# A change to a kernel

A Trainium2 kernel in raw Bass. Each change is traced through the code before it is run; then its result is given, and at the end why.

## The kernel

This version passes the check below. Parts that the changes do not touch are left out, as marked.

~~~python
from contextlib import ExitStack
import concourse.bass as bass
from concourse import mybir
ALU = mybir.AluOpType
ACT = mybir.ActivationFunctionType
AX = mybir.AxisListType
F32 = mybir.dt.float32
BF16 = mybir.dt.bfloat16
I32 = mybir.dt.int32
P = 128
B, T, D = 4, 1024, 128
N = B * T
HEADS, HD = 16, 8
GH = 4
GPB = HEADS // GH
GROUPS = B * GPB
BLK = T // P
PARTS = 3
COMBOS = PARTS * PARTS
KROWS = COMBOS * HD
MROW = 96
# ... lines 22 to 24 left out
UNIT = 512
UPT = UNIT // P
ds = bass.ds
class Mem:
    def __init__(self, nc, ctx, stage):
        self.nc, self.ctx, self.stage, self.sems = nc, ctx, stage, []
    def sb(self, name, shape, dt=F32):
        return self.ctx.enter_context(self.nc.sbuf_tensor(f"{self.stage}_{name}", shape, dt))
    def ps(self, name, shape, dt=F32):
        return self.ctx.enter_context(self.nc.psum_tensor(f"{self.stage}_{name}", shape, dt))
    def sem(self, name):
        self.sems.append(self.ctx.enter_context(self.nc.semaphore(f"{self.stage}_{name}")))
        return self.sems[-1]
# ... lines 38 to 43 left out
    def pair(self, name):
        return [self.sem(f"{name}{k}") for k in range(2)]
class Turns:
    def __init__(self, eng, name, strides, room=4, first=0):
        self.eng = eng
        self.kept = {s: eng.alloc_register(f"{name}_turn_x{s}") for s in strides}
        self.scratch = [eng.alloc_register(f"{name}_value{n}") for n in range(room)]
        self.held = {}
        for s, r in self.kept.items():
            eng.reg_mov(r, s * first)
    def step(self):
        self.held = {}
        for s, r in self.kept.items():
            self.eng.reg_add(r, r, s)
    def at(self, stride, c):
        if c == 0:
            return self.kept[stride]
        if (stride, c) in self.held:
            return self.held[stride, c]
        if len(self.held) == len(self.scratch):
            r = self.held.pop(next(iter(self.held)))
        else:
            r = self.scratch[len(self.held)]
        self.held[stride, c] = r
        self.eng.reg_add(r, self.kept[stride], c)
        return r
class Linear:
    def __init__(self, turns, i, a=1, b=0):
        self.turns, self.i, self.a, self.b = turns, i, a, b
    def __mul__(self, n):
        return Linear(self.turns, self.i, self.a * n, self.b * n)
    def __add__(self, n):
        return Linear(self.turns, self.i, self.a, self.b + n)
    def __sub__(self, n):
        return self + -n
def now(v):
    return v.turns.at(v.a, v.b) if isinstance(v, Linear) else v
def constants(nc, m, dram):
    c = {}
    c["ident"] = m.sb("ident", [P, P])
    c["identb"] = m.sb("identb", [P, P], BF16)
    c["mask_rows"] = m.sb("mask_rows", [P, P], BF16)
    c["mask_cols"] = m.sb("mask_cols", [P, P], BF16)
# ... lines 87 to 89 left out
    filled, made, zero_stored = m.sem("filled"), m.sem("made"), m.sem("zero_stored")
    with nc.Block() as block:
        @block.gpsimd
        def _(pool):
# ... lines 94 to 97 left out
            nc.gpsimd.affine_select(out=c["ident"][:], in_=c["ident"][:], compare_op=ALU.not_equal, fill=1.0,
                                    base=0, pattern=[[-1, P]], channel_multiplier=1).then_inc(made, 1)
            nc.gpsimd.affine_select(out=c["identb"][:], in_=c["identb"][:], compare_op=ALU.not_equal, fill=1.0,
                                    base=0, pattern=[[-1, P]], channel_multiplier=1).then_inc(made, 1)
            nc.gpsimd.affine_select(out=c["mask_rows"][:], in_=c["mask_rows"][:], compare_op=ALU.is_ge, fill=MINUS,
                                    base=0, pattern=[[-1, P]], channel_multiplier=1).then_inc(made, 1)
            nc.gpsimd.affine_select(out=c["mask_cols"][:], in_=c["mask_cols"][:], compare_op=ALU.is_ge, fill=MINUS,
                                    base=0, pattern=[[1, P]], channel_multiplier=-1).then_inc(made, 1)
            nc.gpsimd.affine_select(out=c["strict"][:], in_=c["strict"][:], compare_op=ALU.is_gt, fill=0.0,
                                    base=0, pattern=[[0, GH], [1, P]], channel_multiplier=-1).then_inc(made, 1)
            heads = c["same_head"][:].rearrange("p (g h d) -> p g h d", g=GPB, d=HD)
            for d in range(HD):
                nc.gpsimd.affine_select(out=heads, in_=heads, compare_op=ALU.not_equal, fill=1.0, base=-GH * d,
                                        pattern=[[-GH * HD, GPB], [-1, GH], [0, HD]], channel_multiplier=1).then_inc(made, 1)
# ... lines 112 to 118 left out
def project(nc, dram, c, a):
    with ExitStack() as ctx:
# ... lines 121 to 134 left out
        vp = [m.sb(f"vp{k}", [P, UPT, HEADS, HD + 1]) for k in range(2)]
# ... lines 136 to 143 left out
        bias_ready, ones_ready = m.sem("bias_ready"), m.sem("ones_ready")
        veps_ready, passed = m.pair("veps"), m.sem("passed")
# ... lines 146 to 155 left out
        with nc.Block() as block:
# ... lines 157 to 190 left out
            def _(dve):
# ... lines 192 to 216 left out
                def normalise(i, k):
# ... lines 218 to 221 left out
                    for j in range(UPT):
                        nc.vector.tensor_scalar(xn[k][:, j, :], x[k][:, j, :], mv[k][:, j, 0:1], rstd[k][:, j:j + 1],
                                                ALU.subtract, ALU.mult).then_inc(xn_ready[k], 1)
                def split_first(i, k):
# ... lines 226 to 235 left out
                    nc.vector.tensor_tensor(r[k][:], f[k][:], parts[k][:, :, 0, :], ALU.subtract).then_inc(rest1[k], 1)
# ... lines 237 to 239 left out
                with dve.Fori(0, B - 1) as i:
# ... lines 241 to 248 left out
            def _(pe):
                pe.wait_ge(w_loaded, 64)
                for j in range(3):
                    turned = nc.tensor.transpose(psw[:, j * P:(j + 1) * P], wrow[:, j, :], c["ident"][:])
                pe.wait_ge(w_ready, 3)
                for j in range(3):
                    turned = nc.tensor.matmul(psw[:, 3 * P + j:3 * P + j + 1],
                                              bperm[:, j, :],
                                              c["ident"][0:1, 0:1], start=True, stop=True)
                turned.then_inc(w_turned, 1)
                pe.wait_ge(w_ready, 7)
                with pe.Fori(0, B) as i:
                    for k in range(2):
                        pe.wait_ge(xn_ready[k], i * UPT + UPT)
                        pe.wait_ge(xT_ready[k], i)
                        for j in range(UPT):
                            turned = nc.tensor.transpose(psx[k][:, j * P:(j + 1) * P], xn[k][:, j, :], c["ident"][:])
                        turned.then_inc(xT_made[k], 1)
# ... lines 267 to 273 left out
            def _(act):
                act.wait_ge(bias_ready, 3)
                act.wait_ge(ones_ready, 3)
                def turned(i, k):
# ... lines 278 to 281 left out
                    nc.scalar.activation(vp[k][:, :, :, 0:HD].rearrange("p j h d -> p (j h) d"),
                                         xn[k][:].rearrange("p j (h d) -> p (j h) d", d=HD), ACT.Copy).then_inc(vp_ready[k], 1)
# ... lines 284 to 292 left out
                def second_part(i, k):
# ... lines 294 to 297 left out
                    act.dma_start(dram["fT"][:, :, (ds(i * T + k * UNIT, UNIT) if not isinstance(i, int) else slice(i * T + k * UNIT, i * T + (k + 1) * UNIT))].rearrange("q p t -> p q t"),
                                  f[k][:, 2:4, :]).then_inc(f_stored[k], 16)
                turned(0, 0)
                features(0, 0)
                with act.Fori(0, B - 1) as i:
                    for k in range(2):
                        turned(*ahead(i, k))
                        features(*ahead(i, k))
                        second_part(i, k)
                turned(B - 1, 1)
                features(B - 1, 1)
                for k in range(2):
                    second_part(B - 1, k)
                for k in range(2):
                    act.wait_ge(f_stored[k], B * 16)
            @block.gpsimd
            def _(pool):
                for k in range(2):
                    nc.gpsimd.memset(vp[k][:], 1.0).then_inc(ones_ready, 1)
                nc.gpsimd.memset(power[:], -0.5).then_inc(ones_ready, 1)
                pool.wait_ge(ones_ready, 3)
                def rstd_of(i, k):
                    pool.wait_ge(mean[k], i * UPT + UPT)
                    if not isinstance(i, int) or i + k:
                        pool.wait_ge(rstd_ready[1 - k], i + k)
                    pool.wait_ge(xn_ready[k], i * UPT)
                    pool.sem_inc(passed, 1)
                    nc.gpsimd.tensor_scalar(veps[:], mv[k][:, :, 1], EPS, 1.0, ALU.add, ALU.mult).then_inc(veps_ready[k], 1)
                    pool.wait_ge(veps_ready[k], i + 1)
                    nc.gpsimd.tensor_tensor(rstd[k][:], veps[:], power[:], ALU.pow).then_inc(rstd_ready[k], 1)
                def split_last(i, k):
                    pool.wait_ge(part2[k], i + 1)
                    nc.gpsimd.tensor_tensor(parts[k][:, :, 2, :], r[k][:], parts[k][:, :, 1, :], ALU.subtract).then_inc(part3[k], 1)
                for k in range(2):
                    rstd_of(0, k)
                with pool.Fori(0, B - 1) as i:
                    for k in range(2):
                        rstd_of(i + 1, k)
                        split_last(i, k)
                for k in range(2):
                    split_last(B - 1, k)
# ... lines 339 to 609 stand in the diff
def memory(nc, dram, c, a):
    with ExitStack() as ctx:
        m = Mem(nc, ctx, "mem")
        wrow, wT, wpad = m.sb("wrow", [P, P]), m.sb("wT", [P, P]), m.sb("wpad", [P, GPB, P])
        brow, bias2 = m.sb("brow", [P, P]), m.sb("bias2", [P, P])
        qs = [m.sb(f"qs{k}", [KROWS, GH, T], BF16) for k in range(2)]
        ks = [m.sb(f"ks{k}", [KROWS, GH, T], BF16) for k in range(2)]
        yt, vs, e = m.sb("yt", [P, BLK, D]), m.sb("vs", [P, BLK, D]), m.sb("e", [P, BLK, D])
        kaT, qaT, ka = m.sb("kaT", [P, T]), m.sb("qaT", [P, T]), m.sb("ka", [P, BLK, P])
        yT = m.sb("yT", [P, T])
        x, xb, x1 = m.sb("x", [P, BLK, D]), m.sb("xb", [P, BLK, D]), m.sb("x1", [P, BLK, D])
        state = m.sb("state", [P, BLK, HEADS, 32])
        am = [m.sb(f"am{s}", [P, GH, P]) for s in range(2)]
        ymT = m.sb("ymT", [P, GPB, T])
        ps_t, ps_state, ps_p = m.ps("ps_t", [P, T]), m.ps("ps_state", [P, P]), m.ps("ps_p", [P, HALF, P])
        ps_a = [m.ps(f"ps_a{s}", [P, GH, P]) for s in range(2)]
        ps_y = [m.ps(f"ps_y{s}", [P, HALF, P]) for s in range(2)]
        w_loaded, w_turned, w_ready, w_spread, filled = (m.sem(n) for n in ("w_ld", "w_turned", "w_ready", "w_spread", "filled"))
        bias_ready = m.sem("bias_ready")
        y_loaded, v_loaded, ka_loaded, qa_loaded, x_loaded = (m.sem(n) for n in ("y_ld", "v_ld", "ka_ld", "qa_ld", "x_ld"))
        qs_loaded, ks_loaded = m.pair("qs_ld"), m.pair("ks_ld")
        e_ready, ka_turned, ka_ready, y_turned, yT_ready = (m.sem(n) for n in ("e_ready", "ka_turned", "ka_ready", "y_turned", "yT_ready"))
        state_done, state_ready = m.sem("state_done"), m.sem("state_ready")
        a_done, a_ready, y_done, ym_ready = (m.sem(n) for n in ("a_done", "a_ready", "y_done", "ym_ready"))
        p_done, xb_ready, x1_ready, x1_stored, passed = (m.sem(n) for n in ("p_done", "xb_ready", "x1_ready", "x1_st", "passed"))
        split = [dram["parts"][q * PARTS:(q + 1) * PARTS].rearrange("s b (g d h) t -> (b g) s d (h t)", g=GPB, h=GH) for q in (2, 3)]
        yar = dram["yar"].rearrange("(b g) (j p) n -> b g p j n", b=B, p=P)
        def load_stack(sp, i, hg):
            k = hg % 2
            sp.wait_ge(a_done, i * 32 + (hg - 1) * 8 if hg >= 2 else i * 32)
            for s in range(PARTS):
                at = s * PARTS * HD
                sp.dma_start(qs[k][at:at + PARTS * HD],
                             split[0][i * GPB + hg, s].unsqueeze(0).broadcast_to([PARTS, HD, GH * T])).then_inc(qs_loaded[k], 16)
                sp.dma_start(ks[k][at:at + PARTS * HD], split[1][i * GPB + hg]).then_inc(ks_loaded[k], 16)
        def products(i, hg, b):
            t, k = hg * BLK + b, hg % 2
            if b == 0:
                nc.tensor.wait_ge(qs_loaded[k], now(i * (2 * PARTS * 16) + (hg // 2 + 1) * PARTS * 16))
                nc.tensor.wait_ge(ks_loaded[k], now(i * (2 * PARTS * 16) + (hg // 2 + 1) * PARTS * 16))
            nc.tensor.wait_ge(a_ready, now(i * 32 + t - 1) if t else now(i * 32))
            for h in range(GH):
                done = nc.tensor.matmul(ps_a[t % 2][:, h, :], ks[k][:, h, b * P:(b + 1) * P], qs[k][:, h, b * P:(b + 1) * P],
                                        start=True, stop=True)
            done.then_inc(a_done, 1)
        def outputs(i, hg, b):
            t, half = hg * BLK + b, b // HALF
            out = ps_y[half][:, b % HALF, :]
            if b % HALF == 0:
                if hg:
                    nc.tensor.wait_ge(ym_ready, now(i * 8 + hg * 2 - 1 + half))
# ... lines 661 to 667 left out
            for h in range(GH):
                at = (hg * GH + h) * HD
                done = nc.tensor.matmul(out[32 * h:32 * h + HD], e[:, b, at:at + HD], am[t % 2][:, h, :], start=False, stop=True)
            done.then_inc(y_done, 1)
        def add_state(i, b):
# ... lines 673 to 676 left out
            nc.tensor.matmul(ps_state[:], ka[:, b, :], e[:, b, :], start=b == 0, stop=True,
                             skip_group_check=b > 0).then_inc(state_done, 1)
        with nc.Block() as block:
            @block.sync
            def _(sp):
                sp.dma_start(wrow[:], a["w_proj"]).then_inc(w_loaded, 16)
                sp.dma_start(brow[:], a["b_proj"].rearrange("(o n) -> o n", o=1).broadcast_to([P, P])).then_inc(w_loaded, 16)
                with sp.Fori(0, B) as i:
                    sp.wait_ge(ka_turned, i)
                    sp.dma_start(kaT[:], dram["fT"][1, :, ds(i * T, T)]).then_inc(ka_loaded, 16)
                    sp.wait_ge(e_ready, i)
                    sp.sem_inc(passed, 1)
                    sp.dma_start(vs[:], dram["xn"][ds(i * T + 1, T), :].rearrange("(j p) d -> p j d", p=P)).then_inc(v_loaded, 16)
                    sp.wait_ge(y_turned, i)
                    for g in range(GPB):
                        sp.dma_start(yt[:, :, g * GH * HD:(g + 1) * GH * HD], yar[i, g]).then_inc(y_loaded, 16)
                    sp.wait_ge(y_done, i * 32)
                    sp.sem_inc(passed, 1)
                    sp.dma_start(qaT[:], dram["fT"][0, :, ds(i * T, T)]).then_inc(qa_loaded, 16)
                    load_stack(sp, i, 0)
                    load_stack(sp, i, 1)
                    sp.wait_ge(xb_ready, i)
                    sp.dma_start(x[:], a["x"][ds(i * T, T), :].rearrange("(j p) d -> p j d", p=P)).then_inc(x_loaded, 16)
                    load_stack(sp, i, 2)
                    load_stack(sp, i, 3)
            @block.tensor
            def _(pe):
# ... lines 704 to 706 left out
                pe.wait_ge(filled, 2)
                turns = Turns(pe, "mem_pe", MEM_STRIDES)
                with pe.Fori(0, B) as turn:
                    i = Linear(turns, turn)
                    pe.wait_ge(ka_loaded, now(i * 16 + 16))
                    pe.wait_ge(yT_ready, now(i * 1))
                    for b in range(BLK):
# ... lines 714 to 716 left out
                    for t in range(GPB * BLK):
                        products(i, t // BLK, t % BLK)
                        if t < BLK - 1:
                            add_state(i, t)
                        if t == 0:
                            pe.wait_ge(y_loaded, now(i * 64 + 64))
                            for b in range(BLK):
                                done = nc.tensor.transpose(ps_t[:, b * P:(b + 1) * P], yt[:, b, :], c["ident"][:])
                            done.then_inc(y_turned, 1)
                        if t:
                            outputs(i, (t - 1) // BLK, (t - 1) % BLK)
# ... lines 728 to 730 left out
                    for half in range(2):
                        pe.wait_ge(ym_ready, now(i * 8 + 7 + half))
# ... lines 733 to 811 left out
EXPERTS, HIDDEN, TOP = 8, 256, 2
HC = HIDDEN // P
TILES_IN = N // P
SUB = 2
# ... lines 816 to 841 left out
def route(nc, dram, c, a, stage, src, w, w_loaded, count, choice, t):
    with ExitStack() as ctx:
# ... lines 844 to 846 left out
        ones, before = m.sb("ones", [P, P], BF16), m.sb("before", [P, P], BF16)
# ... lines 848 to 854 left out
        index, order = m.sb("index", [P, UPT, EXPERTS], mybir.dt.uint32), m.sb("order", [P, UPT, EXPERTS])
# ... lines 856 to 865 left out
        base = [m.sb(f"base{k}", [P, UPT, D]) for k in range(2)]
# ... lines 867 to 871 left out
        ps_o = m.ps("ps_o", [P, UPT, D])
        s_loaded, ready, passed, counted = m.sem("s_ld"), m.sem("ready"), m.sem("passed"), m.sem("counted")
# ... lines 874 to 1180 left out
def make_table(nc, dve, t, count, choice, step_dve, tabled):
# ... lines 1182 to 1215 left out
    for e in range(1, EXPERTS):
        did(nc.vector.tensor_scalar(moved[:], choice[:], float(e * REGION), jump[:, e:e + 1], ALU.is_ge, ALU.mult))
        last = choice if e == 1 else total
        did(nc.vector.tensor_tensor(total[:], last[:], moved[:], ALU.add))
    nc.vector.tensor_copy(result_row[:], total[:]).then_inc(tabled, 1)
def run_experts(nc, dram, c, stage, w, w_loaded, count, choice, t):
    with ExitStack() as ctx:
# ... lines 1223 to 1234 left out
        ps_o = m.ps("ps_o", [P, SUB, D])
        step, rows_stored = m.sem("step"), m.sem("rows_stored")
# ... lines 1237 to 1242 left out
        def rows_of(i, q):
            at = (i * AHEAD + q) * ROWS
            return slice(at, at + ROWS) if isinstance(i, int) else ds(at, ROWS)
# ... lines 1246 to 1367 left out
        base = [m.sb(f"base{k}", [P, UPT, D]) for k in range(2)]
        y = [m.sb(f"y{k}", [P, TOP, UPT, D]) for k in range(2)]
        half = m.sb("half", [P, UPT, D])
        out = [m.sb(f"out{k}", [P, UPT, D]) for k in range(2)]
        pos_loaded, gate_loaded, half_ready, out_ready, stored = (m.pair(n) for n in ("pos_ld", "gate_ld", "half", "out", "stored"))
        passed = m.sem("passed")
# ... lines 1374 to 1380 left out
                def loads(i, k):
                    sp.wait_ge(gathered[k], i * 128)
                    sp.dma_start(pos[k][:].rearrange("p n j -> p (n j)"), dram["pos"][unit_no(i, k)].rearrange("u p n -> (u p) n")).then_inc(pos_loaded[k], 16)
                    sp.wait_ge(out_ready[k], i * UPT)
                    sp.dma_start(gate[k][:].rearrange("p n j -> p (n j)"), dram["gate"][unit_no(i, k)].rearrange("u p n -> (u p) n")).then_inc(gate_loaded[k], 16)
                    sp.dma_start(base[k][:], unit_of(dram["base"], i, k)).then_inc(gate_loaded[k], 16)
# ... lines 1387 to 1437 left out
def routing_scratch(nc, m, dram, stages):
    for name, shape, dt in (("ex", (ROWS_EX, D), F32), ("ey", (TILES_EX * ROWS, D), F32), ("base", (N, D), F32),
                            ("pos", (2 * B, P, TOP * UPT), I32), ("gate", (2 * B, P, TOP * UPT), F32)):
        dram[name] = nc.dram_tensor(f"{name}_dram", shape, dt).ap()
# ... lines 1442 to 1444 left out
INNER, STATES, TAPS, DT_RANK = 256, 16, 4, 64
CH = INNER // P
BC = 2 * STATES
# ... lines 1448 to 1471 left out
        stack = [m.sb(f"stack{k}", [PARTS * BC, UNIT], BF16) for k in range(2)]
# ... lines 1473 to 1486 left out
        w_loaded, w_ready, filled, passed, a_ready = (m.sem(n) for n in ("w_ld", "w_ready", "filled", "passed", "a_ready"))
# ... lines 1488 to 1756 left out
        last = B - 1
# ... lines 1758 to 1866 left out
def build(nc, x, w_attn, b_attn, w_k2, b_k2, w_proj, b_proj, W_in, conv_w, conv_b, W_x, W_dt, b_dt, A_log, D_skip, W_out,
          sw1, sw2, sw3, ew1, ew2, ew3, rw, rb, y):
    rows = x.rearrange("b t d -> (b t) d")
    def scratch(name, shape, dt=F32):
        return nc.dram_tensor(name, shape, dt).ap()
# ... lines 1872 to 1892 left out
def kernel(**inputs):
# ... lines 1894 to 1899 left out
    for name in _INS:
        a = _np.ascontiguousarray(inputs[name])
        arrays[f"in_{name}_dram"] = a
        args.append(nc.dram_tensor(f"in_{name}_dram", a.shape, _mybir.dt.from_np(a.dtype), kind="ExternalInput").ap())
    for i, (shape, dtype) in enumerate(_OUTS):
        dt = _mybir.dt.from_np(_np.dtype(dtype))
        args.append(nc.dram_tensor(f"out_{i}_dram", shape, dt, kind="ExternalOutput").ap())
# ... lines 1907 to 1909 left out
~~~

## The check

Each version is built for the chip and then run in the instruction-level simulator with its race detector on. The run must end, and the outputs must be finite and agree with the reference within bounds. A version can fail by a data race, a semaphore race, a deadlock, NaN or inf, wrong values, a read of memory that it has not written, or a refusal by the build. The simulator fills memory that was never written with NaN and refuses most reads of bytes that still belong to an earlier tile.

## Change 1, to the kernel above

~~~diff
--- before.py
+++ after.py
@@ -339,271 +339,367 @@
         m.clear()
 QW = 512
 UNITS = [(0, j) for j in range(4)] + [(1, j) for j in range(8)]
-TILES = [(h, i) for h in range(GH) for i in range(BLK)]
-TPG = len(TILES) + 1
 UPG = len(UNITS)
-ROW_START = 5
-ROW_PACE = 34
-TURN_AT = 10
-STRIDES = sorted({1, 2, 16, 32, UPG, TPG, UPG * GH, PARTS * 16, PARTS * 16})
+STACKS = 4
+RING = 4
+SROWS = KROWS + PARTS
+def rows_of(u):
+    ch, j = UNITS[u]
+    at = max(j * P, ch * QW)
+    return at, (ch + 1) * QW - at
+def on_diagonal(u):
+    return rows_of(u)[0] == UNITS[u][1] * P
+def steps_of(u):
+    return [(u, (0, 1)), (u, (2, 3))] if rows_of(u)[1] > QW // 2 else [(u, (0, 1, 2, 3))]
+STEPS = [s for u in range(UPG) for s in steps_of(u)]
+SPG = len(STEPS)
+ENDS = [max(n for n, s in enumerate(STEPS) if s[0] == u) for u in range(UPG)]
+DIAGONALS = [u for u in range(UPG) if on_diagonal(u)]
+DPG = len(DIAGONALS)
+def row_tiles():
+    out = []
+    for half in range(2):
+        for blk in range(BLK):
+            w = min((blk + 1) * P - half * QW, QW)
+            if w <= 0:
+                continue
+            per = QW // w if QW // w < 3 else GH
+            out += [(blk, half, tuple(range(h, h + per)), w) for h in range(0, GH, per)]
+    return out
+ROWT = row_tiles()
+NROW = len(ROWT)
+TPG = NROW + 1
+PV_LAG = 3
+EARLY = 10
+ROW_STEPS = 12
+TURN_STEP = 13
+ATTN_STRIDES = sorted({4, 8, 16, 4 * TPG, 4 * SPG, 4 * UPG, 4 * DPG, 64})
+def rows_at(s):
+    late = NROW - EARLY
+    here, there = [], []
+    for n in range(EARLY, NROW):
+        if (n - EARLY) * ROW_STEPS // late == s:
+            here.append(n)
+    for n in range(EARLY):
+        if TURN_STEP + n * (SPG - TURN_STEP) // EARLY == s:
+            there.append(n)
+    return here, there
 def attention(nc, dram, c):
     with ExitStack() as ctx:
         m = Mem(nc, ctx, "attn")
-        qs = [m.sb(f"qs{k}", [P, GH, T], BF16) for k in range(2)]
-        ks = [m.sb(f"ks{k}", [P, GH, T], BF16) for k in range(2)]
+        qs = [m.sb(f"qs{k}", [SROWS, GH, T], BF16) for k in range(STACKS)]
+        ks = [m.sb(f"ks{k}", [SROWS, GH, T], BF16) for k in range(STACKS)]
+        ones = m.sb("ones", [PARTS, GH * T], BF16)
         vc = [m.sb(f"vc{k}", [P, BLK, GH * (HD + 1)]) for k in range(2)]
         vw = [m.sb(f"vw{k}", [P, BLK, GH, 32]) for k in range(2)]
-        nm = m.sb("nm", [P, GH * BLK])
+        nm = m.sb("nm", [P, GH, BLK])
+        nm1 = m.sb("nm1", [P, GH, BLK // 2])
         nrest = m.sb("nrest", [P, GH * BLK])
         nparts = m.sb("nparts", [P, PARTS, GH * BLK], BF16)
         nrows = m.sb("nrows", [PARTS * GH * BLK, P], BF16)
-        prob = [m.sb(f"prob{s}", [P, GH, QW]) for s in range(2)]
+        prob = [m.sb(f"prob{s}", [P, GH, QW]) for s in range(RING)]
         o = [m.sb(f"o{ch}", [P, QW]) for ch in range(2)]
         rec = [m.sb(f"rec{ch}", [P, UPT * GH]) for ch in range(2)]
         y = [m.sb(f"y{ch}", [P, UPT, GH, HD]) for ch in range(2)]
-        ps_rows = [m.ps(f"ps_rows{s}", [P, T]) for s in range(2)]
-        ps_cols = [m.ps(f"ps_cols{s}", [P, QW]) for s in range(2)]
+        ps_rows = [m.ps(f"ps_rows{s}", [P, QW]) for s in range(2)]
+        ps_cols = [m.ps(f"ps_cols{s}", [P, 2, QW]) for s in range(2)]
         ps_o = [m.ps(f"ps_o{ch}", [P, QW]) for ch in range(2)]
-        filled, passed = m.sem("filled"), m.sem("passed")
-        q_loaded, k_loaded, v_loaded, v_wide = (m.pair(n) for n in ("q_ld", "k_ld", "v_ld", "v_wide"))
-        rows_done, rows_free = m.pair("rows_done"), m.pair("rows_free")
-        split_a, split_b, split_c, split_d = (m.pair(n) for n in ("split_a", "split_b", "split_c", "split_d"))
-        max_stored = m.pair("max_st")
-        cols_done, prob_done, pv_done = m.pair("cols_done"), m.pair("prob_done"), m.pair("pv_done")
+        filled, passed, ones_ready, ones_stored = (m.sem(n) for n in ("filled", "passed", "ones_ready", "ones_st"))
+        q_loaded, k_loaded = ([m.sem(f"{n}{k}") for k in range(STACKS)] for n in ("q_ld", "k_ld"))
+        v_loaded, v_wide = m.pair("v_ld"), m.sem("v_wide")
+        rows_done, rows_free = m.sem("rows_done"), m.sem("rows_free")
+        joined, split_a, split_b, split_c, split_d = (m.sem(n) for n in ("joined", "split_a", "split_b", "split_c", "split_d"))
+        max_stored = m.sem("max_st")
+        cols_done, prob_done, masked, pv_done = (m.sem(n) for n in ("cols_done", "prob_done", "masked", "pv_done"))
         o_ready, turned, rec_ready, y_ready, y_stored = (m.pair(n) for n in ("o_ready", "turned", "rec", "y_ready", "y_st"))
         vp = dram["vp"].rearrange("(b j p) (g n) -> b g p j n", b=B, p=P, n=GH * (HD + 1))
         split = [dram["parts"][q * PARTS:(q + 1) * PARTS].rearrange("s b (g d h) t -> (b g) s d (h t)", g=GPB, h=GH) for q in range(2)]
         yar = dram["yar"].rearrange("g (c j p) n -> g c p j n", c=2, p=P)
-        def load(sp, i, k):
-            sp.wait_ge(cols_done[k], i * UPG * GH)
+        def load_stack(sp, g, k):
             for s in range(PARTS):
                 at = s * PARTS * HD
+                sp.dma_start(ks[k][at:at + PARTS * HD], split[1][g]).then_inc(k_loaded[k], 16)
                 sp.dma_start(qs[k][at:at + PARTS * HD],
-                             split[0][i * 2 + k, s].unsqueeze(0).broadcast_to([PARTS, HD, GH * T])).then_inc(q_loaded[k], 16)
-                sp.dma_start(ks[k][at:at + PARTS * HD], split[1][i * 2 + k]).then_inc(k_loaded[k], 16)
-            sp.wait_ge(v_wide[k], i)
-            sp.dma_start(vc[k][:], vp[i // 2, (i % 2) * 2 + k]).then_inc(v_loaded[k], 16)
-        def store_max(sp, i, k):
-            sp.wait_ge(rows_free[k], (i + 1) * TPG)
-            sp.dma_start(qs[k][MROW:MROW + PARTS].rearrange("s h (j t) -> s (h j) t", t=P), nrows[:]).then_inc(max_stored[k], 16)
-        def store_y(sp, i, k, ch):
-            sp.wait_ge(y_ready[ch], i * 2 + k + 1)
-            sp.dma_start(yar[i * 2 + k, ch], y[ch][:].rearrange("p j h d -> p j (h d)")).then_inc(y_stored[ch], 16)
-        def row_tile(i, k, n):
-            pe = nc.tensor
+                             split[0][g, s].unsqueeze(0).broadcast_to([PARTS, HD, GH * T])).then_inc(q_loaded[k], 16)
+        def store_max(sp, g, k):
+            sp.wait_ge(rows_free, now(g * TPG + TPG))
+            sp.dma_start(qs[k][KROWS:SROWS].rearrange("s h (j t) -> s (h j) t", t=P), nrows[:]).then_inc(max_stored, 16)
+        def store_y(sp, g, at, ch):
+            sp.wait_ge(y_ready[ch], now(g + 1))
+            sp.sem_inc(passed, 1)
+            sp.dma_start(yar[at, ch], y[ch][:].rearrange("p j h d -> p j (h d)")).then_inc(y_stored[ch], 16)
+        def row_tile(g, k, n, loads):
             if n == 0:
-                pe.wait_ge(q_loaded[k], now((i + 1) * PARTS * 16))
-                pe.wait_ge(k_loaded[k], now((i + 1) * PARTS * 16))
-                pe.wait_ge(rows_free[1 - k], now((i + k) * TPG))
-            if n >= 2:
-                pe.wait_ge(rows_free[k], now(i * TPG + n - 1))
-            h, blk = TILES[n]
-            out = ps_rows[n % 2]
-            for at in range(0, (blk + 1) * P, QW):
-                to = min(at + QW, (blk + 1) * P)
-                last = to == (blk + 1) * P
-                done = nc.tensor.matmul(out[:, at:to], qs[k][0:KROWS, h, blk * P:(blk + 1) * P], ks[k][0:KROWS, h, at:to],
-                                        start=True, stop=not last)
-            done = nc.tensor.matmul(out[:, blk * P:(blk + 1) * P], c["identb"][:], c["mask_rows"][:], start=False, stop=True)
-            done.then_inc(rows_done[k], 1)
-        def turn_max(i, k):
-            nc.tensor.wait_ge(split_d[k], now(i + 1))
-            nc.tensor.wait_ge(rows_free[k], now(i * TPG + TPG - 1))
-            nc.tensor.transpose(turned_max, nparts[:].rearrange("p s n -> p (s n)"), c["identb"][:]).then_inc(rows_done[k], 1)
-        def rows_of(ch, j):
-            at = max(j * P, ch * QW)
-            return at, (ch + 1) * QW - at
-        def col_tile(i, k, u, h):
+                nc.tensor.wait_ge(q_loaded[k], now(loads * (PARTS * 16)))
+                nc.tensor.wait_ge(k_loaded[k], now(loads * (PARTS * 16)))
+            if not isinstance(g, int) or g * TPG + n >= 2:
+                nc.tensor.wait_ge(rows_free, now(g * TPG + (n - 1)))
+            blk, half, heads, w = ROWT[n]
+            out = ps_rows[(k + n) % 2]
+            plain = blk * P >= half * QW + w
+            for x, h in enumerate(heads):
+                done = nc.tensor.matmul(out[:, x * w:(x + 1) * w], qs[k][0:KROWS, h, blk * P:(blk + 1) * P],
+                                        ks[k][0:KROWS, h, half * QW:half * QW + w], start=x == 0,
+                                        stop=plain, skip_group_check=True)
+            if not plain:
+                for x, h in enumerate(heads):
+                    done = nc.tensor.matmul(out[:, (x + 1) * w - P:(x + 1) * w], c["identb"][:], c["mask_rows"][:],
+                                            start=False, stop=True, skip_group_check=True)
+            done.then_inc(rows_done, 1)
+        def turn_max(g, k):
+            nc.tensor.wait_ge(split_d, now(g + 1))
+            nc.tensor.wait_ge(rows_free, now(g * TPG + (NROW - 1)))
+            nc.tensor.transpose(turned_max(k), nparts[:].rearrange("p s n -> p (s n)"), c["identb"][:]).then_inc(rows_done, 1)
+        def turned_max(k):
+            return ps_rows[(k + NROW) % 2][:].bitcast(BF16)[0:PARTS * GH * BLK, 0:P]
+        def col_step(g, k, s):
+            u, heads = STEPS[s]
+            j = UNITS[u][1]
+            at, w = rows_of(u)
+            if s == 0:
+                nc.tensor.wait_ge(max_stored, now(g * 16 + 16))
+            if not isinstance(g, int) or g * SPG + s >= 2:
+                nc.tensor.wait_ge(prob_done, now(g * SPG + (s - 1)))
+            out = ps_cols[s % 2][:].rearrange("p b (x q) -> p (b x) q", x=len(heads) // 2)
+            for x, h in enumerate(heads):
+                done = nc.tensor.matmul(out[:, x, 0:w], ks[k][:, h, j * P:(j + 1) * P], qs[k][:, h, at:at + w],
+                                        start=True, stop=True, skip_group_check=True)
+            done.then_inc(cols_done, 1)
+        def weighted(g, k, u):
             ch, j = UNITS[u]
-            at, w = rows_of(ch, j)
-            q = u * GH + h
-            if q == 0:
-                nc.tensor.wait_ge(max_stored[k], now((i + 1) * 16))
-                nc.tensor.wait_ge(prob_done[1 - k], now((i + k) * UPG * GH))
-            if q >= 2:
-                nc.tensor.wait_ge(prob_done[k], now(i * UPG * GH + q - 1))
-            diagonal = at == j * P
-            out = ps_cols[q % 2]
-            done = nc.tensor.matmul(out[:, 0:w], ks[k][0:MROW + PARTS, h, j * P:(j + 1) * P],
-                                    qs[k][0:MROW + PARTS, h, at:at + w], start=True, stop=not diagonal)
-            if diagonal:
-                done = nc.tensor.matmul(out[:, 0:P], c["identb"][:], c["mask_cols"][:], start=False, stop=True)
-            done.then_inc(cols_done[k], 1)
-        def weighted(i, k, u):
-            ch, j = UNITS[u]
-            at, w = rows_of(ch, j)
+            at, w = rows_of(u)
             if u == 0:
-                nc.tensor.wait_ge(v_wide[k], now(i + 1))
+                nc.tensor.wait_ge(v_wide, now(g + 1))
             if j == 0:
-                nc.tensor.wait_ge(y_ready[ch], now(i * 2 + k))
-            nc.tensor.wait_ge(prob_done[k], now(i * UPG * GH + (u + 1) * GH))
+                nc.tensor.wait_ge(y_ready[ch], now(g * 1))
+            if u in DIAGONALS:
+                nc.tensor.wait_ge(masked, now(g * DPG + (DIAGONALS.index(u) + 1)))
+            else:
+                nc.tensor.wait_ge(prob_done, now(g * SPG + (ENDS[u] + 1)))
             last = (ch, j + 1) not in UNITS
             for h in range(GH):
-                done = nc.tensor.matmul(ps_o[ch][32 * h:32 * h + 32, at - ch * QW:at - ch * QW + w], vw[k][:, j, h, :],
-                                        prob[u % 2][:, h, 0:w], start=j == 0, stop=last)
-            done.then_inc(pv_done[k], 1)
-        def turn(i, k, ch):
-            nc.tensor.wait_ge(o_ready[ch], now(i * 2 + k + 1))
+                done = nc.tensor.matmul(ps_o[ch][32 * h:32 * h + 32, at - ch * QW:at - ch * QW + w], vw[k % 2][:, j, h, :],
+                                        prob[u % RING][:, h, 0:w], start=j == 0, stop=last)
+            done.then_inc(pv_done, 1)
+        def turn_o(g, ch):
+            nc.tensor.wait_ge(o_ready[ch], now(g + 1))
             for b in range(UPT):
                 done = nc.tensor.transpose(ps_o[ch][:, b * P:(b + 1) * P], o[ch][:, b * P:(b + 1) * P], c["ident"][:])
             done.then_inc(turned[ch], 1)
-        def max_tile(i, k, n):
+        def max_tile(g, k, n):
             if n == 0:
-                nc.vector.wait_ge(split_d[1 - k], now(i + k))
-            nc.vector.wait_ge(rows_done[k], now(i * TPG + n + 1))
-            h, blk = TILES[n]
-            nc.vector.tensor_reduce(nm[:, n:n + 1], ps_rows[n % 2][:, 0:(blk + 1) * P], AX.X, ALU.max,
-                                    negate=True).then_inc(rows_free[k], 1)
-        def split_max(dve, i, k):
-            dve.wait_ge(rows_free[k], now(i * TPG + TPG - 1))
-            nc.vector.tensor_copy(nparts[:, 0, :], nm[:]).then_inc(split_a[k], 1)
-            dve.wait_ge(split_a[k], now(i + 1))
-            nc.vector.tensor_tensor(nrest[:], nm[:], nparts[:, 0, :], ALU.subtract).then_inc(split_b[k], 1)
-            dve.wait_ge(split_b[k], now(i + 1))
-            nc.vector.tensor_copy(nparts[:, 1, :], nrest[:]).then_inc(split_c[k], 1)
-            dve.wait_ge(split_c[k], now(i + 1))
-            nc.vector.tensor_tensor(nparts[:, 2, :], nrest[:], nparts[:, 1, :], ALU.subtract).then_inc(split_d[k], 1)
-        def keep_max(dve, i, k):
-            dve.wait_ge(rows_done[k], now((i + 1) * TPG))
-            dve.wait_ge(max_stored[1 - k], now((i + k) * 16))
-            nc.vector.tensor_copy(nrows[:], turned_max).then_inc(rows_free[k], 1)
-        def divide(dve, i, k, ch):
+                nc.vector.wait_ge(split_d, now(g * 1))
+            nc.vector.wait_ge(rows_done, now(g * TPG + (n + 1)))
+            blk, half, heads, w = ROWT[n]
+            to = nm[:, heads[0]:heads[-1] + 1, blk] if half == 0 else nm1[:, heads[0]:heads[-1] + 1, blk - BLK // 2]
+            nc.vector.tensor_reduce(to, ps_rows[(k + n) % 2][:, 0:len(heads) * w].rearrange("p (h w) -> p h w", w=w),
+                                    AX.X, ALU.max, negate=True).then_inc(rows_free, 1)
+        def split_max(dve, g):
+            flat = nm[:].rearrange("p h j -> p (h j)")
+            dve.wait_ge(rows_free, now(g * TPG + NROW))
+            nc.vector.tensor_tensor(nm[:, :, BLK // 2:], nm[:, :, BLK // 2:], nm1[:], ALU.min).then_inc(joined, 1)
+            dve.wait_ge(joined, now(g + 1))
+            nc.vector.tensor_copy(nparts[:, 0, :], flat).then_inc(split_a, 1)
+            dve.wait_ge(split_a, now(g + 1))
+            nc.vector.tensor_tensor(nrest[:], flat, nparts[:, 0, :], ALU.subtract).then_inc(split_b, 1)
+            dve.wait_ge(split_b, now(g + 1))
+            nc.vector.tensor_copy(nparts[:, 1, :], nrest[:]).then_inc(split_c, 1)
+            dve.wait_ge(split_c, now(g + 1))
+            nc.vector.tensor_tensor(nparts[:, 2, :], nrest[:], nparts[:, 1, :], ALU.subtract).then_inc(split_d, 1)
+        def keep_max(dve, g, k):
+            dve.wait_ge(rows_done, now(g * TPG + TPG))
+            dve.wait_ge(max_stored, now(g * 16))
+            nc.vector.tensor_copy(nrows[:], turned_max(k)).then_inc(rows_free, 1)
+        def divide(dve, g, ch):
             by_row = ps_o[ch][:].rearrange("p (n d) -> p n d", d=32)
-            dve.wait_ge(turned[ch], now(i * 2 + k + 1))
+            dve.wait_ge(turned[ch], now(g + 1))
             nc.vector.reciprocal(rec[ch][:], by_row[:, :, HD]).then_inc(rec_ready[ch], 1)
-            dve.wait_ge(rec_ready[ch], now(i * 2 + k + 1))
-            dve.wait_ge(y_stored[ch], now((i * 2 + k) * 16))
+            dve.wait_ge(rec_ready[ch], now(g + 1))
+            dve.wait_ge(y_stored[ch], now(g * 16))
             nc.vector.tensor_tensor(y[ch][:].rearrange("p j h d -> p (j h) d"), by_row[:, :, 0:HD],
                                     rec[ch][:].unsqueeze(2).broadcast_to([P, UPT * GH, HD]), ALU.mult).then_inc(y_ready[ch], 1)
-        def pe_group(i, k, more):
-            ni, nk = (i, 1) if k == 0 else (i + 1, 0)
-            n = 0
-            for u in range(UPG):
-                for h in range(GH):
-                    col_tile(i, k, u, h)
-                    q = u * GH + h
-                    while more and n < len(TILES) and n * ROW_PACE <= (q - ROW_START) * len(TILES):
-                        row_tile(ni, nk, n)
-                        n += 1
-                if u > 0:
-                    weighted(i, k, u - 1)
-                if u == 6:
-                    turn(i, k, 0)
-                if more and u == TURN_AT:
-                    turn_max(ni, nk)
-            weighted(i, k, UPG - 1)
-            turn(i, k, 1)
-        def dve_group(dve, i, k, more):
-            ni, nk = (i, 1) if k == 0 else (i + 1, 0)
-            n = 0
-            for u in range(UPG):
-                for h in range(GH):
-                    q = u * GH + h
-                    while more and n < len(TILES) and n * ROW_PACE <= (q - ROW_START) * len(TILES):
-                        max_tile(ni, nk, n)
-                        n += 1
-                        if n == len(TILES):
-                            split_max(dve, ni, nk)
-                if u == 6:
-                    divide(dve, i, k, 0)
-                if more and u == TURN_AT:
-                    keep_max(dve, ni, nk)
-            divide(dve, i, k, 1)
-        def act_group(act, i, k):
-            for u in range(UPG):
-                ch, j = UNITS[u]
-                w = rows_of(ch, j)[1]
-                if u < 2:
-                    act.wait_ge(pv_done[1 - k], now((i + k) * UPG))
-                else:
-                    act.wait_ge(pv_done[k], now(i * UPG + u - 1))
-                for h in range(GH):
-                    act.wait_ge(cols_done[k], now(i * UPG * GH + u * GH + h + 1))
-                    nc.scalar.activation(prob[u % 2][:, h, 0:w], ps_cols[(u * GH + h) % 2][:, 0:w], ACT.Exp).then_inc(prob_done[k], 1)
-                if u == 5:
-                    keep_o(act, i, k, 0)
-            keep_o(act, i, k, 1)
-        def keep_o(act, i, k, ch):
-            act.wait_ge(pv_done[k], now(i * UPG + (4 if ch == 0 else UPG)))
-            act.wait_ge(turned[ch], now(i * 2 + k))
+        late = [u for u in range(UPG) if ENDS[u] + PV_LAG >= SPG]
+        keep_at = (ENDS[UPG - 1] + PV_LAG - SPG + 2, ENDS[3] + PV_LAG + 1)
+        turn_at = (keep_at[0] + 1, keep_at[1] + 1)
+        def pe_group(g, k, loads, prev, nxt, nxt2):
+            for s in range(SPG):
+                col_step(g, k, s)
+                here, there = rows_at(s)
+                if nxt:
+                    for n in here:
+                        row_tile(g + 1, (k + 1) % STACKS, n, loads(1))
+                if nxt and s == TURN_STEP:
+                    turn_max(g + 1, (k + 1) % STACKS)
+                if nxt2:
+                    for n in there:
+                        row_tile(g + 2, (k + 2) % STACKS, n, loads(2))
+                for u in range(UPG):
+                    if ENDS[u] + PV_LAG == s:
+                        weighted(g, k, u)
+                    if prev and ENDS[u] + PV_LAG == s + SPG:
+                        weighted(g - 1, (k - 1) % STACKS, u)
+                if prev and s == turn_at[0]:
+                    turn_o(g - 1, 1)
+                if s == turn_at[1]:
+                    turn_o(g, 0)
+        def dve_group(dve, g, k, prev, nxt, nxt2):
+            for s in range(SPG):
+                here, there = rows_at(s)
+                if nxt:
+                    for n in here:
+                        max_tile(g + 1, (k + 1) % STACKS, n)
+                if nxt and s == ROW_STEPS - 1:
+                    split_max(dve, g + 1)
+                if nxt and s == TURN_STEP:
+                    keep_max(dve, g + 1, (k + 1) % STACKS)
+                if nxt2:
+                    for n in there:
+                        max_tile(g + 2, (k + 2) % STACKS, n)
+                if prev and s == turn_at[0] + 1:
+                    divide(dve, g - 1, 1)
+                if s == turn_at[1] + 1:
+                    divide(dve, g, 0)
+        def act_group(act, g, k, prev):
+            for s in range(SPG):
+                u, heads = STEPS[s]
+                w = rows_of(u)[1]
+                if heads[0] == 0 and (not isinstance(g, int) or g * UPG + u >= RING):
+                    act.wait_ge(pv_done, now(g * UPG + (u - RING + 1)))
+                act.wait_ge(cols_done, now(g * SPG + (s + 1)))
+                nc.scalar.activation(prob[u % RING][:, heads[0]:heads[-1] + 1, 0:w],
+                                     ps_cols[s % 2][:].rearrange("p b (x q) -> p (b x) q", x=len(heads) // 2)[:, :, 0:w],
+                                     ACT.Exp).then_inc(prob_done, 1)
+                if prev and s == keep_at[0]:
+                    keep_o(act, g - 1, 1)
+                if s == keep_at[1]:
+                    keep_o(act, g, 0)
+        def keep_o(act, g, ch):
+            act.wait_ge(pv_done, now(g * UPG + (4 if ch == 0 else UPG)))
+            act.wait_ge(turned[ch], now(g * 1))
             nc.scalar.activation(o[ch][:], ps_o[ch][:], ACT.Copy).then_inc(o_ready[ch], 1)
-        def sp_group(sp, i, k, more, load_more):
-            ni, nk = (i, 1) if k == 0 else (i + 1, 0)
-            store_y(sp, i, k, 0)
-            if more:
-                store_max(sp, ni, nk)
-            if load_more:
-                load(sp, i + 1, k)
-            store_y(sp, i, k, 1)
-        turned_max = ps_rows[0][:].bitcast(BF16)[0:PARTS * GH * BLK, 0:P]
-        last = GROUPS // 2 - 1
+        def widen(pool, g, k, loads):
+            pool.wait_ge(v_loaded[k % 2], now(loads * 16))
+            if not isinstance(g, int) or g >= 2:
+                pool.wait_ge(pv_done, now((g - 1) * UPG))
+            pool.sem_inc(passed, 1)
+            nc.gpsimd.tensor_copy(vw[k % 2][:, :, :, 0:HD + 1].rearrange("p j h n -> p (j h) n"),
+                                  vc[k % 2][:].rearrange("p j (h n) -> p (j h) n", h=GH)).then_inc(v_wide, 1)
+        def pool_group(pool, g, k, nxt, loads):
+            for d, u in enumerate(DIAGONALS):
+                pool.wait_ge(prob_done, now(g * SPG + (ENDS[u] + 1)))
+                pool.sem_inc(passed, 1)
+                nc.gpsimd.affine_select(out=prob[u % RING][:, :, 0:P], in_=prob[u % RING][:, :, 0:P], compare_op=ALU.is_ge, fill=0.0,
+                                        base=0, pattern=[[0, GH], [1, P]], channel_multiplier=-1).then_inc(masked, 1)
+                if nxt and d == DPG // 2 - 1:
+                    widen(pool, g + 1, (k + 1) % STACKS, loads)
+        def sp_group(sp, g, at, k, prev, nxt, stack, v):
+            if stack:
+                sp.wait_ge(cols_done, now(g * SPG))
+                sp.sem_inc(passed, 1)
+                load_stack(sp, at + 3, (k + 3) % STACKS)
+            if v is not None:
+                sp.wait_ge(v_wide, now(g + 1))
+                sp.sem_inc(passed, 1)
+                sp.dma_start(vc[k % 2][:], v).then_inc(v_loaded[k % 2], 16)
+            if prev:
+                store_y(sp, g - 1, at - 1, 1)
+            store_y(sp, g, at, 0)
+            if nxt:
+                store_max(sp, g + 1, (k + 1) % STACKS)
+        rounds = (GROUPS - 4) // 4
         with nc.Block() as block:
             @block.sync
             def _(sp):
-                sp.wait_ge(filled, 8)
-                load(sp, 0, 0)
-                load(sp, 0, 1)
+                load_stack(sp, 0, 0)
+                for k in range(2):
+                    sp.dma_start(vc[k][:], vp[0, k]).then_inc(v_loaded[k], 16)
+                load_stack(sp, 1, 1)
+                sp.wait_ge(ones_ready, 1)
+                for k in range(STACKS):
+                    sp.dma_start(ks[k][KROWS:SROWS].rearrange("s h t -> s (h t)"), ones[:]).then_inc(ones_stored, 16)
+                load_stack(sp, 2, 2)
                 store_max(sp, 0, 0)
-                with sp.Fori(0, last) as i:
-                    for k in range(2):
-                        sp_group(sp, i, k, True, True)
-                for k in range(2):
-                    sp_group(sp, last, k, k == 0, False)
+                sp_group(sp, 0, 0, 0, False, True, True, vp[0, 2])
+                turns = Turns(sp, "attn_sp", ATTN_STRIDES)
+                with sp.Fori(0, rounds) as turn:
+                    for k in range(4):
+                        g = Linear(turns, turn) * 4 + (k + 1)
+                        sp_group(sp, g, turn * 4 + (k + 1), (k + 1) % 4, True, True, True,
+                                 vp[turn + (k + 3) // 4, (k + 3) % 4])
+                    turns.step()
+                for g in range(GROUPS - 3, GROUPS):
+                    last = g + 1 == GROUPS
+                    sp_group(sp, g, g, g % 4, True, not last, False,
+                             vp[(g + 2) // 4, (g + 2) % 4] if g + 2 < GROUPS else None)
+                store_y(sp, GROUPS - 1, GROUPS - 1, 1)
                 for ch in range(2):
                     sp.wait_ge(y_stored[ch], GROUPS * 16)
             @block.tensor
             def _(pe):
-                pe.wait_ge(filled, 8)
-                for n in range(len(TILES)):
-                    row_tile(0, 0, n)
+                for n in range(NROW):
+                    row_tile(0, 0, n, 1)
                 turn_max(0, 0)
-                turns = Turns(pe, "attn_pe", STRIDES)
-                with pe.Fori(0, last) as turn:
+                for n in range(EARLY):
+                    row_tile(1, 1, n, 1)
+                pe.wait_ge(ones_stored, STACKS * 16)
+                pe_group(0, 0, lambda by: 1, False, True, True)
+                turns = Turns(pe, "attn_pe", ATTN_STRIDES)
+                with pe.Fori(0, rounds) as turn:
                     i = Linear(turns, turn)
-                    for k in range(2):
-                        pe_group(i, k, True)
+                    for k in range(4):
+                        pe_group(i * 4 + (k + 1), (k + 1) % 4, lambda by: i + ((k + 1 + by) // 4 + 1), True, True, True)
                     turns.step()
-                for k in range(2):
-                    pe_group(last, k, k == 0)
+                for g in range(GROUPS - 3, GROUPS):
+                    pe_group(g, g % 4, lambda by: (g + by) // 4 + 1, True, g + 1 < GROUPS, g + 2 < GROUPS)
+                for u in late:
+                    weighted(GROUPS - 1, (GROUPS - 1) % 4, u)
+                turn_o(GROUPS - 1, 1)
             @block.vector
             def _(dve):
-                for k in range(2):
-                    nc.vector.memset(qs[k][P // 2:P], 0.0).then_inc(filled, 1)
-                    nc.vector.memset(ks[k][P // 2:P], 0.0).then_inc(filled, 1)
-                    nc.vector.memset(vw[k][:], 0.0).then_inc(filled, 1)
-                dve.wait_ge(filled, 6)
-                for k in range(2):
-                    nc.vector.memset(ks[k][MROW:P], 1.0).then_inc(filled, 1)
-                for n in range(len(TILES)):
+                nc.vector.memset(ones[:], 1.0).then_inc(ones_ready, 1)
+                for n in range(NROW):
                     max_tile(0, 0, n)
-                split_max(dve, 0, 0)
+                split_max(dve, 0)
                 keep_max(dve, 0, 0)
-                turns = Turns(dve, "attn_dve", STRIDES)
-                with dve.Fori(0, last) as turn:
+                for n in range(EARLY):
+                    max_tile(1, 1, n)
+                dve_group(dve, 0, 0, False, True, True)
+                turns = Turns(dve, "attn_dve", ATTN_STRIDES)
+                with dve.Fori(0, rounds) as turn:
                     i = Linear(turns, turn)
-                    for k in range(2):
-                        dve_group(dve, i, k, True)
+                    for k in range(4):
+                        dve_group(dve, i * 4 + (k + 1), (k + 1) % 4, True, True, True)
                     turns.step()
-                for k in range(2):
-                    dve_group(dve, last, k, k == 0)
+                for g in range(GROUPS - 3, GROUPS):
+                    dve_group(dve, g, g % 4, True, g + 1 < GROUPS, g + 2 < GROUPS)
+                divide(dve, GROUPS - 1, 1)
             @block.scalar
             def _(act):
-                turns = Turns(act, "attn_act", STRIDES)
-                with act.Fori(0, last + 1) as turn:
+                act_group(act, 0, 0, False)
+                turns = Turns(act, "attn_act", ATTN_STRIDES)
+                with act.Fori(0, rounds) as turn:
                     i = Linear(turns, turn)
-                    for k in range(2):
-                        act_group(act, i, k)
+                    for k in range(4):
+                        act_group(act, i * 4 + (k + 1), (k + 1) % 4, True)
                     turns.step()
+                for g in range(GROUPS - 3, GROUPS):
+                    act_group(act, g, g % 4, True)
+                keep_o(act, GROUPS - 1, 1)
             @block.gpsimd
             def _(pool):
-                pool.wait_ge(filled, 8)
-                with pool.Fori(0, last + 1) as i:
-                    for k in range(2):
-                        pool.wait_ge(v_loaded[k], i * 16 + 16)
-                        pool.wait_ge(pv_done[k], i * UPG)
-                        pool.sem_inc(passed, 1)
-                        nc.gpsimd.tensor_copy(vw[k][:, :, :, 0:HD + 1].rearrange("p j h n -> p (j h) n"),
-                                              vc[k][:].rearrange("p j (h n) -> p (j h) n", h=GH)).then_inc(v_wide[k], 1)
+                for k in range(2):
+                    nc.gpsimd.memset(vw[k][:], 0.0).then_inc(filled, 1)
+                pool.wait_ge(filled, 2)
+                widen(pool, 0, 0, 1)
+                pool_group(pool, 0, 0, True, 1)
+                turns = Turns(pool, "attn_pool", ATTN_STRIDES)
+                with pool.Fori(0, rounds) as turn:
+                    i = Linear(turns, turn)
+                    for k in range(4):
+                        pool_group(pool, i * 4 + (k + 1), (k + 1) % 4, True, i * 2 + ((k + 2) // 2 + 1))
+                    turns.step()
+                for g in range(GROUPS - 3, GROUPS):
+                    pool_group(pool, g, g % 4, g + 1 < GROUPS, (g + 1) // 2 + 1)
         m.clear()
 HALF = BLK // 2
 MEM_STRIDES = sorted({1, 2, 7, 8, 16, 32, 64, 2 * PARTS * 16, 2 * PARTS * 16})
~~~

### Trace

1. Hunk order.
 - Constants: `TILES`, `STRIDES` and the row pacing go; `STEPS`, `ENDS`, `DIAGONALS`, `ROWT`, `ATTN_STRIDES` and `rows_at` arrive.
 - Buffers: four q/k stacks of 75 rows, `ones`, `nm1`, and four `prob` slots.
 - PSUM: `ps_rows` 2x1 bank, `ps_cols` 2x2, `ps_o` 2x1.
 - Semaphores: most pairs become one counter; `masked`, `joined`, `ones_ready` and `ones_stored` are new.
 - Helpers: row tiles batch heads, col steps batch 2 or 4 heads, and the causal mask moves to a GpSimd `affine_select` after exp. The max is a `min` of two halves.
 - Driver: group 0 peeled, 3 rounds of four groups, tail 13 to 15.

2. Constants. Widths for u=0..11 are 512,384,256,128,512,512,512,512,512,384,256,128. Those above 256 take two steps, so SPG=20 and ENDS=1,3,4,5,7,9,11,13,15,17,18,19. DIAGONALS is 0-3 and 8-11, so DPG=8. Row tiles: half 0 gives 1+2+4+4+16=27 and half 1 gives 1+2+4+4=11. NROW=38 and TPG=39.

3. Space. PSUM is 2+4+2=8 banks, exactly full. SBUF: eight stacks of 8192 B, `ones` 8192, `prob` 32768, `vw` 8192, `vc` 2304, `o` 4096; about 121 KB, far from the limit. Stage semaphores number 37 against 40 before.

4. Do all register strides exist? The set is {4,8,16,32,48,64,80,156}. `g` needs 4, `g*TPG` 156, `g*SPG` 80, `g*UPG` 48, `g*DPG` 32, `g*16` 64. `loads*(PARTS*16)` with a=1 needs 48, and the pool's `i*2` times 16 needs 32. All are present. sp gains twelve registers; the register limit and sp's other use are not visible.

5. Row ring. The bank is `(k + n) % 2`, and the global index g*39+n has parity g+n because 39 is odd. The turn uses index 38, bank `(k+38)%2`, the same parity. `rows_free >= g*TPG + n-1` means index-2 was reduced. g=1, n=0 waits 38, which is the last reduction of group 0. The turn waits g*39+37, covering index 36. This closes.

6. Accumulation inside a row bank. blk1, half 0: two heads at columns 0:256 and 256:512, start True then False. The Trainium skill's PSUM page says the first matmul clears the whole bank's bits, so head two overwrites and the mask matmuls at 128:256 and 384:512 add. `plain` is true only for half 0, blk 4-7. Is the mask column right? `(x+1)*w-P` is block blk in every non-plain tile.

7. Reduction. `nm[:, heads, blk]` is [P, nh], and the input viewed [P, nh, w] reduces over w. Blocks 4-7 take half 1 in `nm1`; `ALU.min` of negated maxima gives the negated maximum. The flat order h*8+j matches the store's `s (h j) t`. Early tiles of g+2 write `nm` only after `split_d >= g+2`, which group g+1's split reaches. `nparts` is next overwritten after the DVE has met the rows_done of its transpose.

8. Rows 72:75. `ks` rows come from `ones` by DMA after `ones_ready`; PE waits `ones_stored` 64, the full sum of four. `qs` rows come from `store_max`, and `col_step` s=0 waits `max_stored` g*16+16. Later loads write rows 0:72 only. No zero padding is needed, since the operands now stop at 75.

9. Stack reuse. sp_group(g) loads g+3 into stack (g-1)%4 after `cols_done >= g*20`. Groups 0..12 load 3..15. In the tail, `store_max` of 14 writes stack 2, last read by group 10, and sp waited for 240 in group 12. `q_loaded` counts: group 4 waits i+1 with i=1, or 96, after two loads. Closed. `vc` for g+2 waits `v_wide >= g+1`; indices reach vp[3,3] at g=13.

10. Col ring. `ps_cols[s%2]` with SPG even waits `prob_done >= g*20+s-1`. Two heads take one bank each; four heads take 256-column halves, and w is at most 256. Each output is one matmul, so repeated start=True loses no sum. ScalarE reads two banks while PE writes the other pair.

11. Prob ring. Slot u%4, UPG divisible by four; ScalarE waits `pv_done >= g*12+u-3`. Does it deadlock? Unit u starts at step f and needs weighted(u-4), issued at PE step ENDS[u-4]+3, which needs ScalarE finished through ENDS[u-4]+1. u=4: 2<6. u=8: 8<14. u=11: 14<19. u=3: weighted u11 of g-1 at s=2, before step 5. No cycle.

12. Masking. The pool waits `prob_done >= g*20+ENDS[u]+1`, both halves. Pattern column minus partition >= 0 keeps query>=key, and columns 0:P are the diagonal block as `at == j*P`. PE waits `masked` for these units, so ScalarE's overwrite through `pv_done` is ordered after the pool too. exp now sees unmasked future keys whose score can exceed the row's maximum. Overflow would need a difference above about 88; the input scale is not printed. The select replaces the values with 0 rather than multiplying.

13. `widen(g+1)` runs after diagonal u3 and waits `pv_done >= g*12`; PE issues weighted(g-1,u11) at s=2, whose mask was finished in the prior pool group. Group 1 needs no wait, as both memsets passed `filled` 2.

14. Output chain. keep_at=(4,9), turn_at=(5,10), divides at 6 and 11. keep_o(g-1,1) needs pv g*12, from PE s=2. weighted(g,4) at s=10 waits `y_ready[1] >= g`, from DVE step 6, itself after PE step 5. weighted(g,0) at s=4 waits `y_ready[0] >= g`, from the previous group. divide(g,0) needs y_stored[0] g*16, issued in sp_group(g-1). sp then does store_y(g,0) before store_max(g+1); the former is ready at step 11, the latter at 13, both without group g+1. No cycle.

15. Driver edges. Here tiles 10..37 fall on s 0..11, the split at s=11, turn and keep at 13, early tiles at 13..19 after the turn, on both PE and DVE. Rounds cover groups 1..12. The tail runs 13, 14, 15; late units 9, 10, 11 of group 15, then turn, keep and divide follow. Counts agree: rows 624, steps 320, pv 192.

16. Shared counters. `max_stored` has one store in flight, because keep_max(g+1) waits for the earlier one. `passed` is incremented by two engines but never waited on in the attention stage.

17. Weighing. No fault was found. The riskiest new access is the pool's in-place mask on `prob[u % RING]`, closed by `wait_ge(masked, ...)` and `pv_done`. Residual risks are exp range, registers on sp, and global names possibly reused in lines left out. The forecast is a pass.

Verdict before the run: it passes the check (chance of passing: 82 in 100).

### Result

The version passed the check. It also gave the right result on a Trainium2 chip.

## Why change 1 passed

A near version failed with a semaphore race:

~~~text
SemaphoreRace: SP (I-729) waits for semaphore $161 attn_filled >= 1, which can be met by Pool (I-5123) (incremented it to 1) and also by DVE (I-3490) (incremented it to 3): on hardware the wait may pass after either.
~~~

From that version to this one:

~~~diff
--- before.py
+++ after.py
@@ -405,5 +405,5 @@
         ps_cols = [m.ps(f"ps_cols{s}", [P, 2, QW]) for s in range(2)]
         ps_o = [m.ps(f"ps_o{ch}", [P, QW]) for ch in range(2)]
-        filled, passed, ones_stored = m.sem("filled"), m.sem("passed"), m.sem("ones_st")
+        filled, passed, ones_ready, ones_stored = (m.sem(n) for n in ("filled", "passed", "ones_ready", "ones_st"))
         q_loaded, k_loaded = ([m.sem(f"{n}{k}") for k in range(STACKS)] for n in ("q_ld", "k_ld"))
         v_loaded, v_wide = m.pair("v_ld"), m.sem("v_wide")
@@ -615,5 +615,5 @@
                     sp.dma_start(vc[k][:], vp[0, k]).then_inc(v_loaded[k], 16)
                 load_stack(sp, 1, 1)
-                sp.wait_ge(filled, 1)
+                sp.wait_ge(ones_ready, 1)
                 for k in range(STACKS):
                     sp.dma_start(ks[k][KROWS:SROWS].rearrange("s h t -> s (h t)"), ones[:]).then_inc(ones_stored, 16)
@@ -657,5 +657,5 @@
             @block.vector
             def _(dve):
-                nc.vector.memset(ones[:], 1.0).then_inc(filled, 1)
+                nc.vector.memset(ones[:], 1.0).then_inc(ones_ready, 1)
                 for n in range(NROW):
                     max_tile(0, 0, n)
@@ -690,5 +690,5 @@
                 for k in range(2):
                     nc.gpsimd.memset(vw[k][:], 0.0).then_inc(filled, 1)
-                pool.wait_ge(filled, 3)
+                pool.wait_ge(filled, 2)
                 widen(pool, 0, 0, 1)
                 pool_group(pool, 0, 0, True, 1)
~~~

The place that could most easily break is the start-up of rows 72 to 74 of `ks`. Two engines fill memory there: DVE runs `nc.vector.memset(ones[:], 1.0)`, and Pool memsets `vw[0]` and `vw[1]`. SP copies `ones` by DMA after a wait for 1.

In the near version all three memsets raised `filled`, and SP waited `filled >= 1`. The message names the pair. Pool (I-5123) raised it to 1 and DVE (I-3490) raised it to 3, and either could satisfy the wait. If Pool's increment came first, SP could send `ones` before it was written. Its pool wait, `filled >= 3`, needed all three increments, and the message does not name it.

Here DVE's memset is the only increment of `ones_ready`, so `sp.wait_ge(ones_ready, 1)` can be met only by the write that SP reads. `filled` has only Pool's two increments, and `pool.wait_ge(filled, 2)` is their total. The rule comes from the message: a wait must not be satisfiable by different increments, unless each increment it did not count is ordered after the wait or after the increments it counted.

PE then takes the four DMAs through `pe.wait_ge(ones_stored, STACKS * 16)`, 64, the full sum. The other risk, the in-place mask on `prob`, is ordered by `masked` and then `pv_done`. The passing run and the correct chip result agree with both.

The trace in hindsight. The forecast was right. Step 8 closes the decisive place with `ones_ready` and the sum of 64, and step 13 gives both memsets as `filled` 2. No step asks whether two engines raise one counter that is waited on. Step 16 takes up shared counters but covers only `max_stored` and `passed`.

Step 9 is false in "group 4 waits i+1 with i=1". Its row tiles are issued in trip i=0, from groups 2 and 3, and both `loads(2)` and `loads(1)` give i+2. The value 96 stands.

The result settles step 12's exp range for the test's inputs and step 4's doubt about SP registers. It also settles step 17's doubt about global names in left-out lines. Those three doubts rested on inputs or lines not printed.

To carry over. When a new fill on another engine joins start-up memsets, check that each wait for fewer than all increments of a semaphore can be met only by the write it protects, as `ones_ready` ensures here apart from `filled`, or that every increment it does not count is ordered after the wait or after the increments it counts.
